# A change to a kernel

A Trainium2 kernel in raw Bass. Each change is traced through the code before it is run; then its result is given, and at the end why.

## The inputs

From the reference program:

~~~python
kernel_name = 'mk_hybrid_d1_jaxref_r8_5093e1'
~~~

The reference program's inputs, by name, type and shape:

~~~text
L0_attn_a_x: float32 [8, 256, 128]
L0_attn_a_Win: float32 [128, 512]
L0_attn_a_bin: float32 [512]
L0_attn_a_Wx: float32 [256, 40]
L0_attn_a_bx: float32 [40]
L0_attn_a_Wdt: float32 [8, 256]
L0_attn_a_bdt: float32 [256]
L0_attn_a_A_log: float32 [256, 16]
L0_attn_a_Dp: float32 [256]
L0_attn_a_Wout: float32 [256, 128]
L0_attn_a_bout: float32 [128]
L0_attn_b_ternary_factor_u: float32 [1024, 128]
L0_attn_b_ternary_factor_v: float32 [1024, 128]
L0_ffn_Wp1: float32 [128, 128]
L0_ffn_bp1: float32 [128]
L0_ffn_Wp2: float32 [128, 8]
L0_ffn_bp2: float32 [8]
L0_ffn_W1: float32 [8, 128, 256]
L0_ffn_b1: float32 [8, 256]
L0_ffn_W2: float32 [8, 256, 128]
L0_ffn_b2: float32 [8, 128]
L0_ffn_Wo: float32 [128, 128]
L0_ffn_bo: float32 [128]
~~~

## The kernel

This version passes the check below. Parts that the changes do not touch are left out, as marked.

~~~python
from contextlib import ExitStack
import concourse.bass as bass
from concourse import mybir
F32 = mybir.dt.float32
BF16 = mybir.dt.bfloat16
F32R = mybir.dt.float32r
U32 = mybir.dt.uint32
U8 = mybir.dt.uint8
ALU = mybir.AluOpType
ACT = mybir.ActivationFunctionType
AX = mybir.AxisListType.X
P = 128
E_CONST = 2.718281828459045
LOG1P_SPLIT = 2.0 ** -7
def wait(eng, sem, value):
    if not isinstance(value, int) or value > 0:
        eng.wait_ge(sem, value)
class Chain:
    def __init__(self, eng, sem, base):
        self.eng, self.sem, self.count = eng, sem, base
# ... lines 21 to 24 left out
def build(nc, x_in, Win, bin_, Wx, bx, Wdt, bdt, A_log, Dp, Wout, bout, Uf, Vf,
          Wp1, bp1, Wp2, bp2, W1, b1, W2, b2, Wo, bo, out):
    B, S, D = x_in.shape
    DI, NS = A_log.shape
    RK = Wdt.shape[0]
    KD = DI // P
    HB = B // 2
    HT = HB * S
    NBK = HT // 512
# ... lines 34 to 36 left out
    E, _, FH = W1.shape
    SB = S // P
    SCALE = 0.03125
    NIN = 2 * DI // P
    NBC = 2 * NS
    PARTS = 3 * NBC
    ROWS = NIN + 2 * KD + 4
    CB_BIN, CB_DT, CB_DP = 0, NIN, NIN + KD
    CB_BOUT, CB_BO, CB_BP1, CB_BX = ROWS - 4, ROWS - 3, ROWS - 2, ROWS - 1
    assert D == P and S == 256 and NP == 8 and KD == 2 and E == 8 and FH == 2 * P and NBK == 2
    RT_STEPS = 10
    with ExitStack() as ctx:
        def sb(name, shape, dt=F32):
            return ctx.enter_context(nc.sbuf_tensor(name, shape, dt))
        def sem(name):
            return ctx.enter_context(nc.semaphore(name))
        ps = ctx.enter_context(nc.psum_tensor("ps", [P, 8 * 512], F32))
        def bank(i, n=512, at=0):
            return ps[:, 512 * i + at:512 * i + at + n]
        x = sb("x", [P, B * S])
        hT = sb("hT", [P, B * S])
        hs = sb("hs", [P, 2 * HB * P])
        gT = sb("gT", [P, HT])
        ident = sb("ident", [P, P])
# ... lines 61 to 68 stand in the diff
        b12rows = sb("b12rows", [E, 3 * P])
        b12all = sb("b12all", [P, E, 3])
        win = sb("win", [P, 2 * DI])
        wx = sb("wx", [P, KD, PARTS + RK])
        wdt = sb("wdt", [PARTS + RK, DI])
        alog = sb("alog", [P, KD * NS])
        wout = sb("wout", [P, KD, P])
        uvnat = sb("uvnat", [P, 2, NP, P])
# ... lines 77 to 91 stand in the diff
        b12s = sb("b12s", [P, B, 3])
        gf = sb("gf", [P, 2, 2, S])
        rT = sb("rT", [P, 2 * S])
        negA = sb("negA", [P, KD * NS])
        diagD = sb("diagD", [P, KD, P])
        bo3 = sb("bo3", [P, 1])
        with ExitStack() as scan_ctx:
            def early(name, shape, dt=F32):
                return scan_ctx.enter_context(nc.sbuf_tensor(name, shape, dt))
            xs = early("xs", [P, KD, HT])
            zs = early("zs", [P, KD, HT])
            eb = early("eb", [P, KD, HT])
            lnb = early("lnb", [P, KD, HT])
            delta = early("delta", [P, KD, HT])
            u = early("u", [P, KD, HT])
            poly = early("poly", [P, 2, HT])
            small = early("small", [P, HT], U8)
            bcf = early("bcf", [PARTS + RK, HT])
            res = early("res", [PARTS, HT])
            parts = early("parts", [PARTS, HT], BF16)
            mid = early("mid", [PARTS, HT], BF16)
            dA = early("dA", [P, 2, HB, S])
            dBu = early("dBu", [P, 2, HT])
# ... lines 115 to 121 stand in the diff
        v12T_pair = [sb(f"v12T_pair{n}", [P, 2, 2 * S], F32R) for n in range(2)]
        uvT = sb("uvT", [P, 2, 2 * S])
        nat = sb("nat", [P, 2, 4, P])
# ... lines 125 to 128 left out
        ld_rows, ld_mamba, ld_late, ld_nat, ld_scan = (
            sem("ld_rows"), sem("ld_mamba"), sem("ld_late"), sem("ld_nat"), sem("ld_scan"))
        k_pool, k_dve, k_rows, k_cols, k_b12, k_b12c = (
            sem("k_pool"), sem("k_dve"), sem("k_rows"), sem("k_cols"), sem("k_b12"), sem("k_b12c"))
        k_expA, k_nat, k_natlow, k_uvf, k_uvfT, k_split, k_hTlow = (
            sem("k_expA"), sem("k_nat"), sem("k_natlow"), sem("k_uvf"), sem("k_uvfT"), sem("k_split"), sem("k_hTlow"))
        m_poly, m_polypool, m_partspool = sem("m_poly"), sem("m_polypool"), sem("m_partspool")
        fin_g, fin_gT, fin_xp, fin_x = sem("fin_g"), sem("fin_gT"), sem("fin_xp"), sem("fin_x")
# ... lines 137 to 145 stand in the diff
        s_B = [sem(f"s_B{r}") for r in range(2)]
        s_C = [sem(f"s_C{r}") for r in range(2)]
        s_Csb = [sem(f"s_Csb{r}") for r in range(2)]
        s_uB = [[sem(f"s_uB{r}{k}") for k in range(2)] for r in range(2)]
        s_dA = [[sem(f"s_dA{r}{k}") for k in range(2)] for r in range(2)]
        s_scan = [[sem(f"s_scan{r}{k}") for k in range(2)] for r in range(2)]
        s_hC = [[sem(f"s_hC{r}{k}") for k in range(2)] for r in range(2)]
        s_sum = [[sem(f"s_sum{r}{k}") for k in range(2)] for r in range(2)]
# ... lines 154 to 166 left out
        a_qhT = [sem(f"a_qhT{r}") for r in range(2)]
        a_pv = [sem(f"a_pv{r}") for r in range(2)]
        a_v12h = [sem(f"a_v12h{r}") for r in range(2)]
        a_v12 = [sem(f"a_v12{r}") for r in range(2)]
        a_g = [sem(f"a_g{r}") for r in range(2)]
        pool_passed, dve_passed = sem("pool_passed"), sem("dve_passed")
        st_out = sem("st_out")
        xv = x[:].rearrange("p (b k d) -> p b k d", b=B, k=SB)
        x_dram = x_in.rearrange("b (k p) d -> p b k d", p=P)
        out_dram = out.rearrange("b (k p) d -> p b k d", p=P)
# ... lines 177 to 183 stand in the diff
            return not isinstance(v, int)
        def at(v, scale, n):
            return bass.ds(v * scale, n) if runtime(v) else slice(v * scale, v * scale + n)
        def prev_batch(b):
            return bass.ds(b * S - S, S) if runtime(b) else slice((b - 1) * S, b * S)
# ... lines 189 to 195 left out
        def _(sp):
# ... lines 197 to 201 left out
            for i in range(3):
                sp.dma_start(wx[:, :, i * NBC:(i + 1) * NBC], wx_v[:, :, RK:]).then_inc(ld_mamba, 16)
            sp.dma_start(wx[:, :, PARTS:], wx_v[:, :, 0:RK]).then_inc(ld_mamba, 16)
            sp.dma_start(wdt[PARTS:PARTS + RK, :], Wdt).then_inc(ld_mamba, 16)
# ... lines 206 to 212 stand in the diff
            def load_expert(f, i):
# ... lines 214 to 220 stand in the diff
                    wait(sp, f_h, 2 * j - 1 + s)
                    sp.dma_start(w1s[:, s, :], W1[bass.ds(e, 1), :, :].rearrange("a p n -> p (a n)")).then_inc(w1_ld[s], 16)
                    sp.dma_start(b12s[:, at(2 * i + s, 1, 1), :], b12all[:, bass.ds(e, 1), :]).then_inc(w1_ld[s], 16)
                for s in range(2):
                    wait(sp, f_r, 2 * j - 1 + s)
                    sp.dma_start(w2s[:, s, :, :], W2[bass.ds(chosen[s], 1), :, :].rearrange("a (c p) n -> p (a c) n", p=P))\
                        .then_inc(w2_ld[s], 16)
            sp.wait_ge(k_b12c, 1)
            load_expert(0, 0)
            with sp.Fori(1, 4) as i:
                load_expert(0, i)
# ... lines 232 to 239 stand in the diff
        @block.gpsimd
        def _(pool):
            def copy(dst, src):
                return pool.tensor_scalar(dst, src, 1.0, 0.0, ALU.mult, ALU.add)
            k = Chain(pool, k_pool, 0)
            k(pool.memset(ident[:], 0.0))
            k(pool.affine_select(out=ident[:], in_=ident[:], compare_op=ALU.not_equal, fill=1.0, base=0,
# ... lines 247 to 255 left out
            def ln_rstd_(c, nb):
                n = SB * nb
                pool.wait_ge(ln_mv, c + 1)
                pool.tensor_tensor(veps[:, 0:n], mv[:, 0:n, 1], eps[:, 0:n], ALU.add).then_inc(ln_eps, 1)
                pool.wait_ge(ln_eps, c + 1)
# ... lines 261 to 268 stand in the diff
            def split_weights():
                pool.wait_ge(ld_nat, 32)
                copy(uvnat_pair[0][:], uvnat[:]).then_inc(k_nat, 1)
                pool.wait_ge(k_nat, 1)
                pool.tensor_tensor(uvnat_pair[1][:], uvnat[:], uvnat_pair[0][:].bitcast(F32), ALU.subtract)\
# ... lines 274 to 281 left out
            def front(g):
                k_ = Chain(pool, m_partspool, 4 * g)
# ... lines 284 to 290 left out
                k_ = Chain(pool, m_polypool, 3 * g)
# ... lines 292 to 298 left out
            def scan_step(J, r):
                for k in range(2):
                    pool.wait_ge(s_scan[r][k], J + 1)
                    if k == 0:
                        pool.wait_ge(s_Csb[r], J + 1)
                    wait(pool, s_sum[1 - r][k], J + r)
                    pool.tensor_tensor(hC[:, k], h[:, k], Csb[:, r], ALU.mult).then_inc(s_hC[r][k], 1)
            for g in range(2):
                J0 = g * NS // 2
# ... lines 308 to 320 stand in the diff
                    split_stream(i - 1)
            split_stream(3)
# ... lines 323 to 329 left out
            def batch(b, first=False, last=False):
                prepare(pool, b)
                for p in range(NP):
# ... lines 333 to 336 left out
                    if not first and p == 5:
                        rt_exp(RT_AT - 1 + b, 1)
            qh_step(0, 0)
            batch(0, first=True)
            with pool.Fori(1, B - 1) as b:
                batch(b)
# ... lines 343 to 348 stand in the diff
            act.dma_start(rows[CB_DT:CB_DT + KD, :], bdt.rearrange("(c p) -> c p", p=P)).then_inc(ld_rows, 16)
            act.dma_start(rows[CB_DP:CB_DP + KD, :], Dp.rearrange("(c p) -> c p", p=P)).then_inc(ld_rows, 16)
            act.dma_start(rows[CB_BOUT:CB_BOUT + 1, :], bout.rearrange("(c p) -> c p", p=P)).then_inc(ld_rows, 16)
# ... lines 352 to 362 left out
            def ln_copy(c, nb, tok, src):
                act.wait_ge(ln_tp, c + 1)
                act.activation(hT[:, tok], src, ACT.Copy).then_inc(ln_hT, 1)
            def fin_copy(f, nb, src, bias, scale):
                wait(act, fin_xp, f)
                act.activation(gT[:, 0:nb * S], src, ACT.Identity, bias=bias, scale=scale).then_inc(fin_gT, 1)
            def rt_gelu(r, nb, src):
                act.wait_ge(rt_r1, r + 1)
                act.activation(g1[:, 0:nb], src, ACT.Gelu, bias=cols[:, CB_BP1:CB_BP1 + 1]).then_inc(rt_g, 1)
# ... lines 372 to 381 left out
            def scan_step(J, r, j, first=False):
                for k in range(2):
                    if first:
                        act.wait_ge(m_u, 2 * g + k + 1)
                    wait(act, s_scan[1 - r][k], J + r)
                    n = k * NS + r + 2 * j
                    act.activation(dA[:, k, :, 1:], delta[:, k].rearrange("p (b s) -> p b s", s=S)[:, :, 1:],
                                   ACT.Exp, scale=negA[:, at(n, 1, 1)]).then_inc(s_dA[r][k], 1)
# ... lines 390 to 427 stand in the diff
                    wait(act, f_r, 2 * j - 1 + s)
                    act.wait_ge(f_h, 2 * j + s + 1)
                    for c in range(2):
                        ins = act.activation(gf[:, s, c], bank(s, S, c * S), ACT.Gelu,
                                             bias=b12s[:, at(2 * i + s, 1, 1), c])
                    ins.then_inc(f_g, 1)
            def ffn_fin(f, fi):
# ... lines 435 to 445 stand in the diff
                    wait(act, a_qh[(p - 1) % 2][i], cnt(act, b, p - 1))
                    act.activation(tau[:, i], bank(i), ACT.Tanh, scale=0.5).then_inc(a_tau[p % 2][i], 1)
            def uvT_step(b, p):
                act.wait_ge(a_uv[p % 2], cnt(act, b, p))
                wait(act, a_nt[p % 2], cnt(act, b, p - 2))
# ... lines 451 to 491 left out
        def _(pe):
            def turn(dst, src, n=P):
                return pe.transpose(dst, src, ident[0:n, 0:n])
            def ln_turn(c, nb, dst):
                pe.wait_ge(ln_h, c + 1)
                for i in range(SB * nb):
                    ins = turn(dst[:, i * P:(i + 1) * P], hs[:, i * P:(i + 1) * P])
                ins.then_inc(ln_tp, 1)
            def fin_turn(f, nb, dst):
                pe.wait_ge(fin_gT, f + 1)
                for i in range(SB * nb):
                    ins = turn(dst[:, i * P:(i + 1) * P], gT[:, i * P:(i + 1) * P])
# ... lines 504 to 516 stand in the diff
            for c in range(3):
                ins = turn(bank(6, E, c * E), b12rows[:, c * P:(c + 1) * P], E)
# ... lines 519 to 522 left out
            def bcast(J, r, j, which):
                if which == 0:
                    wait(pe, s_uB[1 - r][1], J + r)
                else:
                    wait(pe, s_Csb[1 - r], J + r)
                row = which * NS + r + 2 * j
                for nb in range(NBK):
# ... lines 530 to 613 stand in the diff
                    pe.wait_ge(w1_ld[s], 32 * j + 32)
                    wait(pe, f_g, 2 * j - 1 + s)
                    for c in range(2):
                        ins = pe.matmul(bank(s, S, c * S), w1s[:, s, c * P:(c + 1) * P],
                                        hT[:, bass.ds(i * 2 * S + s * S, S) if runtime(i) else slice((2 * i + s) * S, (2 * i + s + 1) * S)],
                                        start=True, stop=True)
                    ins.then_inc(f_h, 1)
            def ffn_second(f, i):
                j = 4 * f + i
                for s in range(2):
                    pe.wait_ge(w2_ld[s], 16 * j + 16)
                    wait(pe, f_rT, 2 * j - 1 + s)
                    pe.wait_ge(f_g, 2 * j + s + 1)
                    for c in range(2):
                        ins = pe.matmul(bank(2 + 3 * s, S), w2s[:, s, c, :], gf[:, s, c], start=(c == 0), stop=(c == 1))
                    ins.then_inc(f_r, 1)
            def ffn_out(f, i):
                pe.wait_ge(f_rT, 2 * (4 * f + i) + 2)
                pe.matmul(bank(3), wo[:], rT[:], start=True, stop=True).then_inc(fin_g, 1)
# ... lines 633 to 643 stand in the diff
                    ins = pe.matmul(dst, stationary[i], moving[j], start=start and n == 0, stop=stop and n == 2)
                return ins
# ... lines 646 to 698 left out
            def batch(b, first=False, last=False):
                prepare(pe, b)
                for p in range(NP):
# ... lines 702 to 720 left out
                    if not first:
                        if p == 1:
                            pe.wait_ge(fin_x, FIN_AT + b)
                        if p == 3:
                            pe.wait_ge(ln_hT, LN_AT + b)
                        if p == 4:
                            pe.wait_ge(rt_g, RT_AT + b)
                        if p == 5:
                            pe.wait_ge(rt_d, RT_AT + b)
# ... lines 730 to 737 stand in the diff
            turn_uv(0, 0)
            pe.wait_ge(ln_hT, LN_F1 + 4)
# ... lines 740 to 761 left out
        def _(dve):
            def ln_stats(c, nb, blk):
                for i in range(SB * nb):
                    ins = dve.bn_stats(stats[:, i, :], x[:, blk(i)])
                ins.then_inc(ln_stat, 1)
                wait(dve, ln_h, c)
                dve.wait_ge(ln_stat, c + 1)
                dve.sem_inc(dve_passed, 1)
                for i in range(SB * nb):
                    ins = dve.bn_aggr(mv[:, i, :], stats[:, i, :])
                ins.then_inc(ln_mv, 1)
            def ln_norm(c, nb, blk, xh=None):
                wait(dve, ln_tp, c)
                dve.wait_ge(ln_rstd, c + 1)
                for i in range(SB * nb):
                    ins = dve.tensor_scalar(hs[:, i * P:(i + 1) * P], x[:, blk(i)], mv[:, i, 0:1], rstd[:, i:i + 1],
                                            ALU.subtract, ALU.mult)
                ins.then_inc(ln_h, 1)
                if xh is not None:
                    dve.wait_ge(ln_h, c + 1)
                    whole = blk(0, SB * nb)
                    dve.tensor_tensor(x[:, whole], x[:, whole], hs[:, 0:SB * nb * P], ALU.add).then_inc(ln_xh, 1)
            def fin_add(f, nb, tok, src):
                dve.wait_ge(fin_xp, f + 1)
                dve.tensor_tensor(x[:, tok], src, x[:, tok], ALU.add).then_inc(fin_x, 1)
                dve.wait_ge(fin_x, f + 1)
# ... lines 788 to 812 stand in the diff
                        return bass.ds(start * P + i * P, n * P)
                    return slice((start + i) * P, (start + i + n) * P)
                return blk
            dve.memset(dA[:, :, :, 0], 0.0).then_inc(k_dve, 1)
# ... lines 817 to 828 left out
            def scan_step(J, r):
                for k in range(2):
                    if k == 0:
                        dve.wait_ge(s_B[r], J + 1)
                    wait(dve, s_scan[1 - r][k], J + r)
                    dve.tensor_tensor(dBu[:, k], ps[:, 0:HT], u[:, k], ALU.mult).then_inc(s_uB[r][k], 1)
                    dve.wait_ge(s_dA[r][k], J + 1)
                    dve.wait_ge(s_uB[r][k], J + 1)
# ... lines 837 to 869 stand in the diff
                with dve.Fori(J0 + 1, J0 + NS // 2) as J:
# ... lines 871 to 886 stand in the diff
                    if s == 0:
                        wait(dve, fin_g, 2 + j)
                    dve.wait_ge(f_r, 2 * j + s + 1)
                    dve.tensor_scalar(rT[:, s * S:(s + 1) * S], bank(2 + 3 * s, S), b12s[:, at(2 * i + s, 1, 1), 2],
# ... lines 891 to 901 stand in the diff
                wait(dve, a_f[p % 2], cnt(dve, b, p - 2))
                dve.wait_ge(a_pr[p % 2], cnt(dve, b, p))
                dve.tensor_scalar(uvT_pair[0][:, p % 2], bank(5), SCALE, None, ALU.mult).then_inc(a_uvh[p % 2], 1)
# ... lines 905 to 972 left out
~~~

## The check

Each version is built for the chip and then run in the instruction-level simulator with its race detector on. The run must end, and the outputs must be finite and agree with the reference within bounds. A version can fail by a data race, a semaphore race, a deadlock, NaN or inf, wrong values, a read of memory that it has not written, or a refusal by the build. The simulator fills memory that was never written with NaN and refuses most reads of bytes that still belong to an earlier tile.

## Change 1, to the kernel above

~~~diff
--- before.py
+++ after.py
@@ -61,8 +61,8 @@
         sel32 = sb("sel32", [PARTS, NBC], BF16)
         sel = sb("sel", [PARTS, NBC, P], BF16)
         neghalf = sb("neghalf", [P, 2 * HB])
-        econst = sb("econst", [1, HB * E])
-        iota8 = sb("iota8", [1, E])
+        econst = sb("econst", [B, E])
+        iota8 = sb("iota8", [B, E])
         eps = sb("eps", [P, 2 * HB])
         rows = sb("rows", [ROWS, P])
         cols = sb("cols", [P, ROWS])
@@ -77,15 +77,15 @@
         uvnat_pair = [sb(f"uvnat_pair{n}", [P, 2, NP, P], F32R) for n in range(2)]
         wp1 = sb("wp1", [P, P])
         wp2 = sb("wp2", [P, E])
-        bp2r = sb("bp2r", [1, E])
+        bp2r = sb("bp2r", [B, E])
         wo = sb("wo", [P, P])
         stats = sb("stats", [P, 2 * HB, 6])
         mv = sb("mv", [P, 2 * HB, 2])
         veps = sb("veps", [P, 2 * HB])
         rstd = sb("rstd", [P, 2 * HB])
-        g1 = sb("g1", [P, HB])
-        rt = sb("rt", [1, 6, HB, E])
-        rs = sb("rs", [1, 6, HB])
+        g1 = sb("g1", [P, B])
+        rt = sb("rt", [B, 6, E])
+        rs = sb("rs", [B, 6])
         idx = sb("idx", [1, 2 * B], U32)
         w1s = sb("w1s", [P, 2, FH])
         w2s = sb("w2s", [P, 2, 2, P])
@@ -115,7 +115,7 @@
             h = early("h", [P, 2, HT])
             hC = early("hC", [P, 2, HT])
             Csb = early("Csb", [P, 2, HT])
-            yT = eb
+            yT = early("yT", [P, KD, HT])
         uvfT = [sb(f"uvfT{n}", [P, 2, CR], F32R) for n in range(2)]
         hT_pair = [sb(f"hT_pair{n}", [P, B * S], F32R) for n in range(2)]
         uvT_pair = [sb(f"uvT_pair{n}", [P, 2, 2 * S], F32R) for n in range(2)]
@@ -137,9 +137,10 @@
         ln_stat, ln_mv, ln_eps, ln_rstd, ln_h, ln_xh, ln_tp, ln_hT = (
             sem("ln_stat"), sem("ln_mv"), sem("ln_eps"), sem("ln_rstd"), sem("ln_h"), sem("ln_xh"),
             sem("ln_tp"), sem("ln_hT"))
-        rt_r1, rt_g, rt_r2, rt_d, rt_pow, rt_idx, rt_chain = (
+        rt_r1, rt_g, rt_r2, rt_d, rt_pow, rt_idx, rt_chain, rt_row = (
             sem("rt_r1"), sem("rt_g"), sem("rt_r2"), sem("rt_d"), sem("rt_pow"), sem("rt_idx"),
-            sem("rt_chain"))
+            sem("rt_chain"), sem("rt_row"))
+        rt_turned = sem("rt_turned")
         m_inp, m_silu, m_xp, m_bcf, m_parts, m_chain, m_dt, m_abs, m_e, m_ln, m_rel, m_u, m_y = (
             sem("m_inp"), sem("m_silu"), sem("m_xp"), sem("m_bcf"), sem("m_parts"), sem("m_chain"),
             sem("m_dt"), sem("m_abs"), sem("m_e"), sem("m_ln"), sem("m_rel"), sem("m_u"), sem("m_y"))
@@ -177,7 +178,7 @@
         hTv = hT[:].rearrange("p (b s) -> p b s", s=S)
         LN_A0, LN_A1, LN_F1, LN_AT = 0, 2, 4, 8
         FIN_A, FIN_F1, FIN_AT, FIN_F2 = 0, 2, 6, 14
-        RT_A, RT_AT = 0, 2
+        RT_A, RT_AT = 0, 1
         XH_A, XH_AT = 0, 2
         block = ctx.enter_context(nc.Block())
         def runtime(v):
@@ -206,7 +207,7 @@
             sp.dma_start(wout[:], Wout.rearrange("(k p) n -> p k n", p=P)).then_inc(ld_late, 16)
             sp.dma_start(wp1[:], Wp1).then_inc(ld_late, 16)
             sp.dma_start(wp2[:], Wp2).then_inc(ld_late, 16)
-            sp.dma_start(bp2r[:], bp2.rearrange("(a e) -> a e", a=1)).then_inc(ld_late, 16)
+            sp.dma_start(bp2r[:], bp2.rearrange("(a e) -> a e", a=1).to_broadcast([B, E])).then_inc(ld_late, 16)
             sp.dma_start(wo[:], Wo).then_inc(ld_late, 16)
             sp.dma_start(uvnat[:, 0], Uf.rearrange("(c p) d -> p c d", p=P)).then_inc(ld_nat, 16)
             sp.dma_start(uvnat[:, 1], Vf.rearrange("(c p) d -> p c d", p=P)).then_inc(ld_nat, 16)
@@ -214,7 +215,7 @@
                 j = 4 * f + i
                 chosen = []
                 for s in range(2):
-                    wait(sp, rt_idx, (RT_A + 2 if runtime(i) or i >= 2 else RT_A + 1) if f == 0 else RT_AT + 2 * i + s + 1)
+                    wait(sp, rt_idx, RT_A + 1 if f == 0 else RT_AT + 2 * i + s + 1)
                     chosen.append(sp.value_load(idx[0:1, at(2 * i + (f * B + s), 1, 1)], min_val=0, max_val=E - 1))
                 for s in range(2):
                     e = chosen[s]
@@ -232,8 +233,6 @@
             load_expert(1, 0)
             with sp.Fori(1, 4) as i:
                 load_expert(1, i)
-                sp.wait_ge(fin_x, FIN_F2 + i)
-                sp.dma_start(out_dram[:, bass.ds(2 * i - 2, 2)], xv[:, bass.ds(2 * i - 2, 2)]).then_inc(st_out, 16)
             sp.wait_ge(fin_x, FIN_F2 + 4)
             sp.dma_start(out_dram[:, B - 2:B], xv[:, B - 2:B]).then_inc(st_out, 16)
             sp.wait_ge(st_out, 16 * 4)
@@ -261,8 +260,7 @@
                 pool.tensor_tensor(rstd[:, 0:n], veps[:, 0:n], neghalf[:, 0:n], ALU.pow).then_inc(ln_rstd, 1)
             def rt_exp(r, nb):
                 pool.wait_ge(rt_d, r + 1)
-                pool.tensor_tensor(rt[:, 2, 0:nb], econst[:, 0:nb * E].rearrange("a (b e) -> a b e", e=E),
-                                   rt[:, 1, 0:nb], ALU.pow).then_inc(rt_pow, 1)
+                pool.tensor_tensor(rt[0:nb, 2], econst[0:nb], rt[0:nb, 1], ALU.pow).then_inc(rt_pow, 1)
             for g in range(2):
                 ln_rstd_(LN_A0 + g, HB)
             k(copy(sel[:], sel32[:].unsqueeze(2).to_broadcast([PARTS, NBC, P])))
@@ -308,13 +306,15 @@
                 if g == 0:
                     split_weights()
                 front(g)
+                if g:
+                    ln_rstd_(LN_A1, HB)
                 for r in range(2):
                     scan_step(J0, r)
                 with pool.Fori(J0 + 1, J0 + NS // 2) as J:
                     for r in range(2):
                         scan_step(J, r)
-                ln_rstd_(LN_A1 + g, HB)
-                rt_exp(RT_A + g, HB)
+            ln_rstd_(LN_A1 + 1, HB)
+            rt_exp(RT_A, B)
             for i in range(4):
                 ln_rstd_(LN_F1 + i, 2)
                 if i:
@@ -343,6 +343,9 @@
             batch(B - 1, last=True)
             ln_rstd_(LN_AT + B - 1, 1)
             rt_exp(RT_AT + B - 1, 1)
+            for i in range(3):
+                pool.wait_ge(fin_x, FIN_F2 + i + 1)
+                pool.dma_start(out_dram[:, 2 * i:2 * i + 2], xv[:, 2 * i:2 * i + 2]).then_inc(st_out, 16)
         @block.scalar
         def _(act):
             act.dma_start(rows[0:NIN, :], bin_.rearrange("(c p) -> c p", p=P)).then_inc(ld_rows, 16)
@@ -390,38 +393,47 @@
                 act.wait_ge(s_C[r], J + 1)
                 wait(act, s_hC[r][1], J)
                 act.copy(Csb[:, r], ps[:, 2 * 512:2 * 512 + HT]).then_inc(s_Csb[r], 1)
+            def tail_first(g):
+                act.wait_ge(fin_g, FIN_A + g + 1)
+                fin_copy(FIN_A + g, HB, ps[:, 4 * 512:4 * 512 + HT], cols[:, CB_BOUT:CB_BOUT + 1], 1.0)
             for g in range(2):
                 for t in range(2 * NIN):
                     mc, nb = (t % 2) + 2 * (t // 4), (t // 2) % 2
                     dst = (xs if mc < KD else zs)[:, mc % KD, nb * 512:(nb + 1) * 512]
+                    if t == 4:
+                        wait(act, m_y, 2 * g)
                     act.wait_ge(m_inp, 8 * g + t + 1)
-                    act.activation(dst, bank(t % 4), ACT.Silu, bias=cols[:, CB_BIN + mc:CB_BIN + mc + 1])\
+                    act.activation(dst, bank(t), ACT.Silu, bias=cols[:, CB_BIN + mc:CB_BIN + mc + 1])\
                         .then_inc(m_silu, 1)
                 act.preload_act_table_set("natural_log_exp_and_others")
                 for k in range(KD):
+                    dt = ps[:, (2 - 2 * k) * 512:(4 - 2 * k) * 512]
                     act.wait_ge(m_dt, 2 * g + k + 1)
-                    act.activation(eb[:, k], ps[:, (4 + 2 * k) * 512:(6 + 2 * k) * 512], ACT.Abs,
-                                   bias=cols[:, CB_DT + k:CB_DT + k + 1]).then_inc(m_abs, 1)
+                    act.activation(eb[:, k], dt, ACT.Abs, bias=cols[:, CB_DT + k:CB_DT + k + 1]).then_inc(m_abs, 1)
+                    act.activation(delta[:, k], dt, ACT.Relu, bias=cols[:, CB_DT + k:CB_DT + k + 1]).then_inc(m_rel, 1)
                 for k in range(KD):
                     act.wait_ge(m_abs, 2 * g + k + 1)
                     act.activation(eb[:, k], eb[:, k], ACT.Exp, scale=-1.0).then_inc(m_e, 1)
                 for k in range(KD):
                     act.wait_ge(m_e, 2 * g + k + 1)
                     act.activation(lnb[:, k], eb[:, k], ACT.Ln, bias=1.0).then_inc(m_ln, 1)
+                if g:
+                    tail_first(0)
                 J0 = g * NS // 2
                 for r in range(2):
                     scan_step(J0, r, 0, first=True)
+                    if g and r == 0:
+                        ln_copy(LN_A1, HB, slice(0, HT), ps[:, 4 * 512:4 * 512 + HT])
                 with act.Fori(1, NS // 2) as j:
                     for r in range(2):
                         scan_step(j + J0, r, j)
-                act.wait_ge(fin_g, FIN_A + g + 1)
-                fin_copy(FIN_A + g, HB, ps[:, 0:HT], cols[:, CB_BOUT:CB_BOUT + 1], 1.0)
-                ln_copy(LN_A1 + g, HB, slice(g * HT, (g + 1) * HT), ps[:, 0:HT])
-                rt_gelu(RT_A + g, HB, bank(2, HB))
+            tail_first(1)
             for i in range(8):
                 low, w, c = i // 4, i // 2 % 2, i % 2
                 act.wait_ge(k_uvf, i + 1)
-                act.copy(uvfT[low][:, w, c * 512:(c + 1) * 512], bank(4 + i % 4)).then_inc(k_uvfT, 1)
+                act.copy(uvfT[low][:, w, c * 512:(c + 1) * 512], bank(i % 4)).then_inc(k_uvfT, 1)
+            ln_copy(LN_A1 + 1, HB, slice(HT, 2 * HT), ps[:, 4 * 512:4 * 512 + HT])
+            rt_gelu(RT_A, B, bank(6, B))
             def ffn_gelu(f, i):
                 j = 4 * f + i
                 for s in range(2):
@@ -435,11 +447,14 @@
                 act.wait_ge(fin_g, fi - (B if f else 0) + 1)
                 fin_copy(fi, 2, bank(3), bo3[:, 0:1], 0.3)
             ffn_gelu(0, 0)
-            with act.Fori(1, 4) as i:
+            ffn_fin(0, FIN_F1)
+            ffn_gelu(0, 1)
+            with act.Fori(2, 4) as i:
                 ffn_fin(0, FIN_F1 + i - 1)
                 ffn_gelu(0, i)
-                ln_copy(LN_F1 + i - 1, 2, bass.ds(i * 2 * S - 2 * S, 2 * S), bank(7))
+                ln_copy(LN_F1 + i - 2, 2, bass.ds(i * 2 * S - 4 * S, 2 * S), bank(7))
             ffn_fin(0, FIN_F1 + 3)
+            ln_copy(LN_F1 + 2, 2, slice(4 * S, 6 * S), bank(7))
             def tanh_step(b, p):
                 for i in range(2):
                     act.wait_ge(a_f[p % 2], cnt(act, b, p))
@@ -504,13 +519,11 @@
                 ins.then_inc(fin_xp, 1)
             def rt_first(c, r, nb, b, dst):
                 pe.wait_ge(ln_hT, c + 1)
-                last = hTv[:, at(b, 1, nb), S - 1] if runtime(b) or nb == 1 else hTv[:, b:b + nb, S - 1]
+                last = hTv[:, at(b, 1, nb), S - 1]
                 pe.matmul(dst[:, 0:nb], wp1[:], last, start=True, stop=True).then_inc(rt_r1, 1)
             def rt_second(r, nb, dst):
                 pe.wait_ge(rt_g, r + 1)
-                for i in range(nb):
-                    ins = pe.matmul(dst[0:1, 64 + i * E:64 + (i + 1) * E], g1[:, i:i + 1], wp2[:], start=True, stop=True)
-                ins.then_inc(rt_r2, 1)
+                pe.matmul(dst[0:nb, 64:64 + E], g1[:, 0:nb], wp2[:], start=True, stop=True).then_inc(rt_r2, 1)
             pe.wait_ge(k_pool, 2)
             pe.wait_ge(ld_rows, 16 * 13)
             turn(bank(7, ROWS), rows[:], ROWS).then_inc(k_rows, 1)
@@ -530,84 +543,116 @@
                     ins = pe.matmul(bank(2 * which + nb), sel[:, at(row, 1, 1), :].rearrange("q a m -> q (a m)"),
                                     parts[:, nb * 512:(nb + 1) * 512], start=True, stop=True)
                 ins.then_inc((s_B if which == 0 else s_C)[r], 1)
-            def add_up(J, r, stop=False):
-                for k in range(2):
-                    pe.wait_ge(s_hC[r][k], J + 1)
-                    for nb in range(NBK):
-                        ins = pe.matmul(bank(4 + 2 * k + nb), ident[:], hC[:, k, nb * 512:(nb + 1) * 512],
-                                        start=False, stop=stop)
-                    ins.then_inc(s_sum[r][k], 1)
-            for g in range(2):
-                pe.wait_ge(ln_hT, LN_A0 + 1 if g == 0 else LN_A1 + 1)
-                if g:
-                    pe.wait_ge(rt_d, RT_A + g)
-                for t in range(2 * NIN):
-                    mc, nb = (t % 2) + 2 * (t // 4), (t // 2) % 2
-                    if t >= 4:
-                        pe.wait_ge(m_silu, 8 * g + t - 3)
-                    if t == 4 and g == 0:
-                        pe.wait_ge(ln_hT, LN_A0 + 2)
-                    pe.matmul(bank(t % 4), win[:, mc * P:(mc + 1) * P], hT[:, g * HT + nb * 512:g * HT + (nb + 1) * 512],
-                              start=True, stop=True).then_inc(m_inp, 1)
-                    if t in (4, 5):
-                        nb = t - 4
-                        pe.wait_ge(m_silu, 8 * g + 2 * nb + 2)
-                        for k in range(KD):
-                            ins = pe.matmul(ps[0:PARTS + RK, (4 + nb) * 512:(5 + nb) * 512], wx[:, k, :],
-                                            xs[:, k, nb * 512:(nb + 1) * 512], start=(k == 0), stop=(k == KD - 1))
-                        ins.then_inc(m_xp, 1)
+            def add_up(J, r, k, stop=False):
+                pe.wait_ge(s_hC[r][k], J + 1)
+                for nb in range(NBK):
+                    ins = pe.matmul(bank(4 + 2 * k + nb), ident[:], hC[:, k, nb * 512:(nb + 1) * 512],
+                                    start=False, stop=stop)
+                ins.then_inc(s_sum[r][k], 1)
+            def in_projection(g, t):
+                mc, nb = (t % 2) + 2 * (t // 4), (t // 2) % 2
+                pe.matmul(bank(t), win[:, mc * P:(mc + 1) * P], hT[:, g * HT + nb * 512:g * HT + (nb + 1) * 512],
+                          start=True, stop=True).then_inc(m_inp, 1)
+            def x_projection(g, nb):
+                pe.wait_ge(m_silu, 8 * g + 2 * nb + 2)
+                for k in range(KD):
+                    ins = pe.matmul(bank(nb)[0:PARTS + RK, :], wx[:, k, :], xs[:, k, nb * 512:(nb + 1) * 512],
+                                    start=(k == 0), stop=(k == KD - 1))
+                ins.then_inc(m_xp, 1)
+            def dt_projection(g):
+                pe.wait_ge(m_silu, 8 * g + 4)
+                pe.wait_ge(m_bcf, 2 * g + NBK)
                 for k in range(KD):
                     for nb in range(NBK):
-                        pe.wait_ge(m_bcf, 2 * g + NBK)
-                        ins = pe.matmul(bank(4 + 2 * k + nb), wdt[PARTS:PARTS + RK, k * P:(k + 1) * P],
+                        ins = pe.matmul(bank(2 - 2 * k + nb), wdt[PARTS:PARTS + RK, k * P:(k + 1) * P],
                                         bcf[PARTS:PARTS + RK, nb * 512:(nb + 1) * 512], start=True, stop=True)
                     ins.then_inc(m_dt, 1)
+            def first_rows(g):
                 pe.wait_ge(m_parts, g + 1)
+                pe.wait_ge(k_pool, 11)
+                pe.wait_ge(m_rel, 2 * g + KD)
+                for which in range(2):
+                    bcast(g * NS // 2, 0, 0, which)
+            def states(g):
                 J0 = g * NS // 2
-                pe.wait_ge(m_silu, 8 * g + 8)
-                pe.wait_ge(k_pool, 11)
-                for which in range(2):
-                    bcast(J0, 0, 0, which)
-                pe.wait_ge(k_dve, 3)
                 for k in range(KD):
-                    pe.wait_ge(m_abs, 2 * g + k + 1)
-                    pe.wait_ge(m_rel, 2 * g + k + 1)
                     for nb in range(NBK):
                         pe.matmul(bank(4 + 2 * k + nb), diagD[:, k, :], xs[:, k, nb * 512:(nb + 1) * 512],
                                   start=True, stop=False)
                 for which in range(2):
                     bcast(J0, 1, 0, which)
-                add_up(J0, 0)
+                for k in range(KD):
+                    add_up(J0, 0, k)
                 with pe.Fori(1, NS // 2) as j:
                     J = pe.snap(j + J0)
                     for which in range(2):
                         bcast(J, 0, j, which)
-                    add_up(J - 1, 1)
+                    for k in range(KD):
+                        add_up(J - 1, 1, k)
                     for which in range(2):
                         bcast(J, 1, j, which)
-                    add_up(J, 0)
-                add_up(J0 + NS // 2 - 1, 1, stop=True)
+                    for k in range(KD):
+                        add_up(J, 0, k)
+            def out_projection(g):
                 pe.wait_ge(ld_late, 16 * 5)
+                pe.wait_ge(m_y, 2 * g + 2)
                 for nb in range(NBK):
                     for k in range(KD):
-                        pe.wait_ge(m_y, 2 * g + k + 1)
-                        ins = pe.matmul(bank(nb), wout[:, k, :], yT[:, k, nb * 512:(nb + 1) * 512],
+                        ins = pe.matmul(bank(4 + nb), wout[:, k, :], yT[:, k, nb * 512:(nb + 1) * 512],
                                         start=(k == 0), stop=(k == KD - 1))
                 ins.then_inc(fin_g, 1)
-                fin_turn(FIN_A + g, HB, ps[:, 2 * 512:2 * 512 + HT])
-                ln_turn(LN_A1 + g, HB, ps[:, 0:HT])
-                rt_first(LN_A1 + g, RT_A + g, HB, g * HB, bank(2))
-                rt_second(RT_A + g, HB, bank(2))
+                fin_turn(FIN_A + g, HB, ps[:, 6 * 512:6 * 512 + HT])
+            pe.wait_ge(ln_hT, LN_A0 + 1)
+            for t in range(4):
+                in_projection(0, t)
+            for nb in range(NBK):
+                x_projection(0, nb)
+            pe.wait_ge(ln_hT, LN_A0 + 2)
+            pe.wait_ge(k_b12c, 1)
+            for t in range(4, 8):
+                in_projection(0, t)
+            dt_projection(0)
+            first_rows(0)
+            pe.wait_ge(m_silu, 8)
+            pe.wait_ge(k_dve, 3)
+            states(0)
+            J_END = NS // 2
+            pe.wait_ge(s_uB[1][1], J_END)
+            pe.wait_ge(s_Csb[1], J_END)
+            for t in range(4):
+                in_projection(1, t)
+            for k in range(KD):
+                add_up(J_END - 1, 1, k, stop=True)
+                x_projection(1, k)
+            pe.wait_ge(m_y, 2)
+            for t in range(4, 8):
+                in_projection(1, t)
+            dt_projection(1)
+            pe.wait_ge(m_silu, 16)
+            out_projection(0)
+            first_rows(1)
+            ln_turn(LN_A1, HB, ps[:, 4 * 512:4 * 512 + HT])
+            pe.wait_ge(ln_hT, LN_A1 + 1)
+            pe.wait_ge(fin_x, FIN_A + 1)
+            states(1)
+            for k in range(KD):
+                add_up(2 * J_END - 1, 1, k, stop=True)
+            out_projection(1)
             pe.wait_ge(k_natlow, 1)
             for i in range(8):
                 low, w, c = i // 4, i // 2 % 2, i % 2
                 if low:
                     pe.wait_ge(k_uvfT, i - 3)
                 for n in range(4):
-                    ins = turn(bank(4 + i % 4, P, n * P), uvnat_pair[low][:, w, 4 * c + n, :].bitcast(F32))
+                    ins = turn(bank(i % 4, P, n * P), uvnat_pair[low][:, w, 4 * c + n, :].bitcast(F32))
                 ins.then_inc(k_uvf, 1)
+            ln_turn(LN_A1 + 1, HB, ps[:, 4 * 512:4 * 512 + HT])
+            pe.wait_ge(fin_x, FIN_A + 2)
+            rt_first(LN_A1 + 1, RT_A, B, 0, bank(6))
+            rt_second(RT_A, B, bank(6))
+            pe.wait_ge(rt_row, 1)
+            turn(bank(6, B, P)[0:1, :], rs[:, 4:5], B).then_inc(rt_turned, 1)
             pe.wait_ge(k_uvfT, 8)
-            pe.wait_ge(rt_d, RT_A + 2)
             def ffn_hidden(f, i):
                 j = 4 * f + i
                 for s in range(2):
@@ -633,11 +678,15 @@
             ffn_hidden(0, 0)
             ffn_second(0, 0)
             ffn_out(0, 0)
-            with pe.Fori(1, 4) as i:
+            ffn_hidden(0, 1)
+            fin_turn(FIN_F1, 2, bank(4))
+            ffn_second(0, 1)
+            ffn_out(0, 1)
+            with pe.Fori(2, 4) as i:
                 ffn_hidden(0, i)
                 fin_turn(FIN_F1 - 1 + i, 2, bank(4))
                 ffn_second(0, i)
-                ln_turn(LN_F1 - 1 + i, 2, bank(7))
+                ln_turn(LN_F1 - 2 + i, 2, bank(7))
                 ffn_out(0, i)
             def split_matmul(dst, stationary, moving, start=True, stop=True):
                 for n, (i, j) in enumerate(((0, 0), (0, 1), (1, 0))):
@@ -730,8 +779,10 @@
                     if not (last and p == NP - 1):
                         turn_uv(b, p + 1)
             fin_turn(FIN_F1 + 3, 2, bank(4))
+            ln_turn(LN_F1 + 2, 2, bank(7))
             pe.wait_ge(k_hTlow, 1)
             project(0, 0)
+            pe.wait_ge(ln_hT, LN_F1 + 3)
             ln_turn(LN_F1 + 3, 2, bank(7))
             project(0, 1)
             messages(0, 0)
@@ -788,25 +839,27 @@
             def rt_logits(r, nb, src):
                 k = Chain(dve, rt_chain, r * RT_STEPS)
                 dve.wait_ge(rt_r2, r + 1)
-                k(dve.tensor_tensor(rt[:, 0, 0:nb], src[0:1, 64:64 + nb * E].rearrange("a (b e) -> a b e", e=E),
-                                    bp2r[:].unsqueeze(1).to_broadcast([1, nb, E]), ALU.add))
-                k(dve.tensor_reduce(rs[:, 0, 0:nb], rt[:, 0, 0:nb], AX, ALU.max))
-                dve.tensor_tensor(rt[:, 1, 0:nb], rt[:, 0, 0:nb], rs[:, 0, 0:nb].unsqueeze(2).to_broadcast([1, nb, E]),
-                                  ALU.subtract).then_inc(rt_d, 1)
+                k(dve.tensor_tensor(rt[0:nb, 0], src[0:nb, 64:64 + E], bp2r[0:nb], ALU.add))
+                k(dve.tensor_reduce(rs[0:nb, 0:1], rt[0:nb, 0], AX, ALU.max))
+                dve.tensor_tensor(rt[0:nb, 1], rt[0:nb, 0], rs[0:nb, 0:1].to_broadcast([nb, E]), ALU.subtract)\
+                    .then_inc(rt_d, 1)
             def rt_choose(r, nb, col):
                 k = Chain(dve, rt_chain, r * RT_STEPS + 2)
                 dve.wait_ge(rt_pow, r + 1)
-                k(dve.tensor_reduce(rs[:, 1, 0:nb], rt[:, 2, 0:nb], AX, ALU.add))
-                k(dve.reciprocal(rs[:, 2, 0:nb], rs[:, 1, 0:nb]))
-                k(dve.tensor_tensor(rt[:, 3, 0:nb], rt[:, 2, 0:nb], rs[:, 2, 0:nb].unsqueeze(2).to_broadcast([1, nb, E]),
-                                    ALU.mult))
-                k(dve.tensor_reduce(rs[:, 3, 0:nb], rt[:, 3, 0:nb], AX, ALU.max))
-                k(dve.tensor_tensor(rt[:, 4, 0:nb], rt[:, 3, 0:nb], rs[:, 3, 0:nb].unsqueeze(2).to_broadcast([1, nb, E]),
-                                    ALU.is_ge))
-                k(dve.tensor_scalar(rt[:, 4, 0:nb], rt[:, 4, 0:nb], -float(E), None, ALU.mult))
-                k(dve.tensor_tensor(rt[:, 5, 0:nb], rt[:, 4, 0:nb], iota8[:].unsqueeze(1).to_broadcast([1, nb, E]), ALU.add))
-                k(dve.tensor_reduce(rs[:, 4, 0:nb], rt[:, 5, 0:nb], AX, ALU.min))
-                dve.tensor_copy(idx[:, col], rs[:, 4, 0:nb]).then_inc(rt_idx, 1)
+                k(dve.tensor_reduce(rs[0:nb, 1:2], rt[0:nb, 2], AX, ALU.add))
+                k(dve.reciprocal(rs[0:nb, 2:3], rs[0:nb, 1:2]))
+                k(dve.tensor_tensor(rt[0:nb, 3], rt[0:nb, 2], rs[0:nb, 2:3].to_broadcast([nb, E]), ALU.mult))
+                k(dve.tensor_reduce(rs[0:nb, 3:4], rt[0:nb, 3], AX, ALU.max))
+                k(dve.tensor_tensor(rt[0:nb, 4], rt[0:nb, 3], rs[0:nb, 3:4].to_broadcast([nb, E]), ALU.is_ge))
+                k(dve.tensor_scalar(rt[0:nb, 4], rt[0:nb, 4], -float(E), None, ALU.mult))
+                k(dve.tensor_tensor(rt[0:nb, 5], rt[0:nb, 4], iota8[0:nb], ALU.add))
+                k(dve.tensor_reduce(rs[0:nb, 4:5], rt[0:nb, 5], AX, ALU.min))
+                if nb == 1:
+                    dve.tensor_copy(idx[:, col], rs[0:1, 4:5]).then_inc(rt_idx, 1)
+                else:
+                    dve.sem_inc(rt_row, 1)
+                    dve.wait_ge(rt_turned, 1)
+                    dve.tensor_copy(idx[:, col], bank(6, nb, P)[0:1, :]).then_inc(rt_idx, 1)
             def blocks(start, scale=1):
                 def blk(i, n=1):
                     if runtime(start):
@@ -837,33 +890,46 @@
                     wait(dve, s_hC[1 - r][k], J + r)
                     dve.tensor_tensor_scan(h[:, k], dA[:, k].rearrange("p b s -> p (b s)"), dBu[:, k], 0.0,
                                            ALU.mult, ALU.add).then_inc(s_scan[r][k], 1)
+            def xp_copy(g, nb):
+                dve.wait_ge(m_xp, 2 * g + nb + 1)
+                dve.tensor_scalar(bcf[:, nb * 512:(nb + 1) * 512], bank(nb)[0:PARTS + RK, :],
+                                  cols[0:PARTS + RK, CB_BX:CB_BX + 1], None, ALU.add).then_inc(m_bcf, 1)
+            def gated(g, k):
+                dve.wait_ge(s_sum[1][k], (g + 1) * NS // 2)
+                dve.tensor_tensor(yT[:, k], ps[:, (4 + 2 * k) * 512:(6 + 2 * k) * 512], zs[:, k], ALU.mult)\
+                    .then_inc(m_y, 1)
             FRONT = 9
+            def series(g, k, k_):
+                dve.wait_ge(m_e, 2 * g + k + 1)
+                e = eb[:, k]
+                k_(dve.tensor_scalar(small[:], e, LOG1P_SPLIT, None, ALU.is_lt))
+                if k == 0:
+                    k_(dve.tensor_scalar(dBu[:, 0], e, 1.0 / 3.0, -0.5, ALU.mult, ALU.add))
+                    k_(dve.tensor_tensor(dBu[:, 1], dBu[:, 0], e, ALU.mult))
+                    k_(dve.scalar_tensor_tensor(out=poly[:, 0], in0=dBu[:, 1], scalar=1.0, in1=e, op0=ALU.add,
+                                                op1=ALU.mult))
+                else:
+                    dve.wait_ge(m_poly, g + 1)
+            def finish_delta(g, k, k_):
+                dve.wait_ge(m_ln, 2 * g + k + 1)
+                k_(dve.copy_predicated(lnb[:, k], small[:], poly[:, k]))
+                k_(dve.tensor_tensor(delta[:, k], delta[:, k], lnb[:, k], ALU.add))
+                dve.tensor_tensor(u[:, k], delta[:, k], xs[:, k], ALU.mult).then_inc(m_u, 1)
+            xp_banks = ps[:, 6 * 512:6 * 512 + HT]
+            for nb in range(NBK):
+                xp_copy(0, nb)
             for g in range(2):
                 k_ = Chain(dve, m_chain, g * FRONT)
-                for nb in range(NBK):
-                    dve.wait_ge(m_xp, 2 * g + nb + 1)
-                    dve.tensor_scalar(bcf[:, nb * 512:(nb + 1) * 512], ps[0:PARTS + RK, (4 + nb) * 512:(5 + nb) * 512],
-                                      cols[0:PARTS + RK, CB_BX:CB_BX + 1], None, ALU.add).then_inc(m_bcf, 1)
-                for k in range(KD):
-                    dve.wait_ge(m_abs, 2 * g + k + 1)
-                    dve.tensor_scalar(delta[:, k], ps[:, (4 + 2 * k) * 512:(6 + 2 * k) * 512],
-                                      cols[:, CB_DT + k:CB_DT + k + 1], 0.0, ALU.add, ALU.max).then_inc(m_rel, 1)
-                for k in range(KD):
-                    dve.wait_ge(m_e, 2 * g + k + 1)
-                    e = eb[:, k]
-                    k_(dve.tensor_scalar(small[:], e, LOG1P_SPLIT, None, ALU.is_lt))
-                    if k == 0:
-                        k_(dve.tensor_scalar(dBu[:, 0], e, 1.0 / 3.0, -0.5, ALU.mult, ALU.add))
-                        k_(dve.tensor_tensor(dBu[:, 1], dBu[:, 0], e, ALU.mult))
-                        k_(dve.scalar_tensor_tensor(out=poly[:, 0], in0=dBu[:, 1], scalar=1.0, in1=e, op0=ALU.add,
-                                                    op1=ALU.mult))
-                    else:
-                        dve.wait_ge(m_poly, g + 1)
-                    dve.wait_ge(m_ln, 2 * g + k + 1)
-                    k_(dve.copy_predicated(lnb[:, k], small[:], poly[:, k]))
-                    k_(dve.tensor_tensor(delta[:, k], delta[:, k], lnb[:, k], ALU.add))
-                    dve.tensor_tensor(u[:, k], delta[:, k], xs[:, k], ALU.mult).then_inc(m_u, 1)
+                series(g, 0, k_)
+                if g:
+                    fin_add(FIN_A, HB, slice(0, HT), xp_banks)
+                    ln_stats(LN_A1, HB, blocks(0))
+                finish_delta(g, 0, k_)
+                series(g, 1, k_)
+                finish_delta(g, 1, k_)
                 dve.wait_ge(m_u, 2 * g + 2)
+                if g:
+                    ln_norm(LN_A1, HB, blocks(0), xh=XH_A)
                 J0 = g * NS // 2
                 for r in range(2):
                     scan_step(J0, r)
@@ -871,16 +937,15 @@
                     for r in range(2):
                         scan_step(J, r)
                 for k in range(KD):
-                    dve.wait_ge(s_sum[1][k], J0 + NS // 2)
-                    dve.tensor_tensor(yT[:, k], ps[:, (4 + 2 * k) * 512:(6 + 2 * k) * 512], zs[:, k], ALU.mult)\
-                        .then_inc(m_y, 1)
-                fin_add(FIN_A + g, HB, slice(g * HT, (g + 1) * HT), ps[:, 2 * 512:2 * 512 + HT])
-                ln_stats(LN_A1 + g, HB, blocks(g * 2 * HB))
-                ln_norm(LN_A1 + g, HB, blocks(g * 2 * HB), xh=XH_A + g)
-                if g == 0:
-                    dve.wait_ge(ld_late, 16 * 5)
-                rt_logits(RT_A + g, HB, bank(2))
-                rt_choose(RT_A + g, HB, slice(g * HB, (g + 1) * HB))
+                    gated(g, k)
+                    if g == 0:
+                        xp_copy(1, k)
+            fin_add(FIN_A + 1, HB, slice(HT, 2 * HT), xp_banks)
+            ln_stats(LN_A1 + 1, HB, blocks(2 * HB))
+            ln_norm(LN_A1 + 1, HB, blocks(2 * HB), xh=XH_A + 1)
+            dve.wait_ge(ld_late, 16 * 5)
+            rt_logits(RT_A, B, bank(6))
+            rt_choose(RT_A, B, slice(0, B))
             def ffn_bias(f, i):
                 j = 4 * f + i
                 for s in range(2):
@@ -891,11 +956,15 @@
                                       None, ALU.add).then_inc(f_rT, 1)
             ffn_bias(0, 0)
             dve.wait_ge(ln_xh, XH_A + 2)
-            with dve.Fori(1, 4) as i:
+            fin_add(FIN_F1, 2, slice(0, 2 * S), bank(4))
+            ln_stats(LN_F1, 2, blocks(0))
+            ffn_bias(0, 1)
+            with dve.Fori(2, 4) as i:
+                ln_norm(LN_F1 - 2 + i, 2, blocks(i * 4 - 8))
                 fin_add(FIN_F1 - 1 + i, 2, bass.ds(i * 2 * S - 2 * S, 2 * S), bank(4))
                 ln_stats(LN_F1 - 1 + i, 2, blocks(i * 4 - 4))
                 ffn_bias(0, i)
-                ln_norm(LN_F1 - 1 + i, 2, blocks(i * 4 - 4))
+            ln_norm(LN_F1 + 2, 2, blocks(8))
             fin_add(FIN_F1 + 3, 2, slice(6 * S, 8 * S), bank(4))
             ln_stats(LN_F1 + 3, 2, blocks(12))
             def uv_step(b, p):
~~~

### Trace

1. Hunks in order.
- `econst`, `iota8`, `bp2r`, `rt`, `rs` move to B partitions, and `g1` to B columns.
- `yT` gets its own tensor instead of `eb`.
- `rt_row` and `rt_turned` are new; RT_AT goes from 2 to 1.
- The `bp2r` load broadcasts, and the f == 0 `rt_idx` wait becomes 1.
- Three output stores move from SP to gpsimd.
- Pool does LN_A1 inside g == 1, and one router pass for all B.
- ACT reads `bank(t)` for t up to 7, computes `delta` by Relu, and gains `tail_first`. Its uvfT copies use banks 0-3.
- PE is split into functions and overlaps g=1's front with g=0's tail. A transpose of `rs` is added.
- The first FFN's `ln_norm`, `ln_turn` and `ln_copy` lag one trip.
- DVE follows the same order.

2. Space. NBK == 2 and S == 256 give HT = 1024; B = 8 fits the 6+8 counts of FIN_AT and FIN_F2. `yT` adds 8192 bytes per partition. If NS = 16, the persistent tensors sum to about 78 KB and the early ones to about 120 KB with `yT`, roughly 198,000 bytes against about 212,800. The margin is about 15 KB, so no refusal arises here.

3. Front banks, g=0. Tiles t=0..3 use banks 0-3. `x_projection` nb=0 waits `m_silu` 2, so bank 0 has been read and both `xs` halves exist; nb=1 waits 4. `dt_projection` waits `m_silu` 4 and `m_bcf` 2: k=0 writes banks 2-3, k=1 writes banks 0-1, which `xp_copy` has read. ACT's `(2 - 2 * k)` names the same banks. Could tiles 4..7 overwrite setup data in banks 6 and 7? Bank 6 is covered by `pe.wait_ge(k_b12c, 1)`. The bank 7 copy feeds `cols`, and PE has already waited on Silus that use `cols`. The copying lines are left out, though the semaphore names fit.

4. `delta` is now written by ACT's Relu and read by DVE in `finish_delta`, which waits only for `m_ln`. Is Relu finished? It sits before Exp and Ln on ScalarE's strict FIFO queue, and the kernel elsewhere lets a last instruction's increment cover earlier ones, as in `ffn_gelu`. PE's `first_rows` waits `m_rel` 2g+2 before overwriting banks 0-3. That closes both readers.

5. Overlap into g=1. `s_uB[1][1]` reaches 8 and `s_Csb[1]` reaches 8 before tiles 0..3 enter banks 0-3, so the DVE and ACT readers are done. The last `add_up(7,1,k)` alternates with `x_projection(1,k)`, waiting `m_silu` 10 and 12. DVE does `gated(0,0)`, `xp_copy(1,0)`, `gated(0,1)`, `xp_copy(1,1)`: it needs `s_sum[1][0]` 8, `m_xp` 3, `s_sum[1][1]` 8, `m_xp` 4, in PE's order. No cycle. Tiles 4..7 wait `m_y` 2, which frees banks 4-7, and ACT waits `m_y` 2 before overwriting `zs`.

6. `parts` is rewritten by Pool's front(1). Is g=0's last broadcast finished? PE broadcast, then `x_projection`, then `m_xp`, then `m_bcf` form the chain. Pool's own wait is in left-out lines, unchanged; `m_bcf` still implies it.

7. g=1 tail of half 0. PE: `m_silu` 16, `out_projection(0)` into banks 4-5, `fin_g` 1. ACT has emitted `m_e` and `m_ln` before `tail_first(0)`, then gives `fin_gT` 1. `fin_turn` fills banks 6-7 and DVE's `fin_add` reads them after `series(1,0)`. Pool finishes front(1), then `ln_rstd_(2)` waits `ln_mv` 3, which DVE gives before waiting on `m_poly` 2. DVE `ln_norm` follows `m_u` 4, so `ln_h` 3 lets PE turn into banks 4-5. ACT reaches `ln_copy` after its r=0 step, which needs `s_C[0]` 9; PE issued that in `first_rows(1)` before `ln_turn`. PE then waits `ln_hT` 3 and `fin_x` 1 before the diagonal matmuls in banks 4-7. All five queues advance.

8. Scans J=8..15. `bcast(8,0)` needs `s_uB[1][1]` 8, held. `bcast(8,1)` needs `s_uB[0][1]` 9, which DVE gives after `ln_norm`. `s_sum` gains one per k and J as before, ending at 16 for the final `gated`. The chain count is 6+3 = 9 = FRONT. `yT` for g=1 is written after PE's later `s_sum`, so its old reader is done.

9. Reused early memory. `uvfT` falls over `xs` and `zs`. ACT writes it after `tail_first(1)`, which waits `fin_g` 2, itself after `m_y` 4, so `zs` and `xs` have been read. Banks 0-3 are idle by then through `s_hC` and `m_y`.

10. Router. PE waits `fin_x` 2 before bank 6 and `ln_hT` 4 before reading `hTv`. `g1` [128,8] by `wp2` gives [8,8] at columns 64..71. `bp2r` receives eight equal rows; a DMA source may repeat. The reductions are [8,8] to [8,1]. Chain steps are 2+8 = 10 = RT_STEPS, so the next base of 10 matches RT_AT = 1. Is `rs` complete at `dve.sem_inc(rt_row, 1)`? A sequencer increment is no completion signal, but the reduce went through `k(...)`. The Chain body is left out; the unchained `u` multiply after `k_` shows that it waits afterwards. The transpose of [8,1] gives [1,8] at partition 0, and `rt_turned` guards the copy. Pool's pow stays in partitions 0-7. The fills of `econst` and `iota8` are left out, and a [:] fill covers the new rows.

11. Router indices. f=0 waits `rt_idx` 1, incremented after all eight are written. f=1 batch b waits 1+b+1, the value after r=1+b. No early read.

12. First FFN lag. DVE trip i=2: `ln_norm(4)`, `fin_add(3)`, `ln_stats(5)`; trip 3: norm 5, add 4, stats 6; afterwards norm 6 on blocks(8), add 5, stats 7. Each `ln_stats(c)` needs `ln_h` c, just supplied. PE's `ln_turn(4)` at i=2 and `ln_turn(5)` at i=3 match the `ln_copy` offsets 0 and 2S. Bank 7 reuse at i=3 is covered by `f_g`, since gelu 3 follows `ln_copy(4)`. Bank 4 reuse is covered by `f_rT`, bank 3 by `fin_gT`. Pool's stream 2 waits behind `ln_copy(6)`, after `ln_rstd_(7)`, so PE's `ln_turn(6)` is not blocked.

13. After that, `project(0, 0)` may run while ACT reads bank 7. Its banks are left out, but it precedes `ln_turn` into bank 7 with no evacuation wait, which suggests other banks. The new `ln_hT` 7 wait guards that turn.

14. Stores. Pool waits `fin_x` 15, 16, 17 and SP 18; four increments of 16 meet `16 * 4` only when all have landed. Slices 0:2, 2:4, 4:6 and 6:8 cover the output.

15. Weighing: no printed line yields a fault. The riskiest access is the PE turn of `rs`, closed by Chain's wait before `rt_row`; next is the bank 7 overlap with the unseen `project`. The left-out fill of `iota8` is a smaller risk. The forecast is that it passes.

Verdict before the run: it passes the check (chance of passing: 82 in 100).

### Result

The version failed with a semaphore race.

~~~text
SemaphoreRace: SP (I-343) increments semaphore 227:st_out from 48 to 64 and is not ordered after Pool (I-4668)'s wait for it >= 48, which can be met by Pool (I-773) (incremented it to 16), Pool (I-775) (incremented it to 32), Pool (I-777) (incremented it to 48) and also by Pool (I-775) (incremented it to 32), Pool (I-777) (incremented it to 48) and this update: on hardware the wait may pass after either.
~~~

## Trying a fix

The message names Pool's wait for `st_out` >= 48 (I-4668) and SP's increment from 48 to 64 (I-343). The change moved three stores to Pool, 3 * 16 = 48, and left the last on SP. No printed Pool line waits for `st_out`; the wait is likely one that closes Pool's queue for its own stores. SP issues its store after `fin_x` 18, ordered neither after that wait nor after Pool's three increments. Its 16 may therefore stand in for the first store's 16. Step 14 checked only the total of 64. Pool's `.then_inc(st_out, 16)` set this off. A repair must keep SP's increment out of Pool's count. A semaphore for Pool's stores does so.

~~~diff
--- before.py
+++ after.py
@@ -173,4 +173,5 @@
         pool_passed, dve_passed = sem("pool_passed"), sem("dve_passed")
         st_out = sem("st_out")
+        st_out_pool = sem("st_out_pool")
         xv = x[:].rearrange("p (b k d) -> p b k d", b=B, k=SB)
         x_dram = x_in.rearrange("b (k p) d -> p b k d", p=P)
@@ -236,5 +237,6 @@
             sp.wait_ge(fin_x, FIN_F2 + 4)
             sp.dma_start(out_dram[:, B - 2:B], xv[:, B - 2:B]).then_inc(st_out, 16)
-            sp.wait_ge(st_out, 16 * 4)
+            sp.wait_ge(st_out_pool, 16 * 3)
+            sp.wait_ge(st_out, 16)
         @block.gpsimd
         def _(pool):
@@ -346,5 +348,5 @@
             for i in range(3):
                 pool.wait_ge(fin_x, FIN_F2 + i + 1)
-                pool.dma_start(out_dram[:, 2 * i:2 * i + 2], xv[:, 2 * i:2 * i + 2]).then_inc(st_out, 16)
+                pool.dma_start(out_dram[:, 2 * i:2 * i + 2], xv[:, 2 * i:2 * i + 2]).then_inc(st_out_pool, 16)
         @block.scalar
         def _(act):
~~~

Only Pool's three stores raise `st_out_pool`, so any wait for 48 needs all three. Only SP's store raises `st_out`, and SP waits for 16 there and 48 on the other, so the end still covers all four stores. One semaphore is added; number 227 of 256 suggests room. The remaining risk is a wrong value or a second race that the first report hid, in the router or the lagged FFN; it seems modest. Chance of passing: 88 in 100.

The patched version passed the check.

The run confirms that giving Pool's stores their own semaphore removes the race; the patched version was not run on a chip. All four stores keep their queues, and no overlap or part of the change is lost. The place of Pool's wait was inferred: a wait for 48 has to follow Pool's third store, the diff prints Pool's code from there to its end, and no line of it waits. "Step 14 checked only the total of 64" is false: it also checked the `fin_x` waits and the slices.

## Why change 1 failed

The race detector's rule decides: an increment that a wait did not count, and that may stand in for one it counted, is safe only when ordered after the wait or after the increments it counted. Before the change, every printed `st_out` increment and wait was SP's.

On a chip (not run) the output was likely safe: SP's `sp.wait_ge(st_out, 16 * 4)` needs all four full increments, and no printed Pool work follows the stores. Only the early Pool wait was ambiguous.

The trace in hindsight. Step 14 went wrong. It said "four increments of 16 meet `16 * 4` only when all have landed", which is true of SP's wait. It took that for the only wait on `st_out` and never asked whether increments from two issuing queues were ordered against each other.

The printed code showed the exposure: two queues raised one semaphore. `fin_x` orders DVE's work before each store, not one store before another, so a wait on a partial count could be ambiguous. The Pool wait itself is not printed.

Step 13 inferred from the absence of a wait that `project` uses other banks, which is a hint and not a proof, since those banks are left out. The patched version passed with that code unchanged. Step 15 inherited the miss from step 14 and named no risk in the stores.

To carry over. When a change moves some DMAs of a stream to another issuing queue, check for each wait on their completion semaphore that every increment it does not count is ordered after that wait or after the increments that it counts. A semaphore for each queue settles this between queues, not among the DMAs of one queue; a correct grand total covers only the wait for that total.
